# A change to a kernel

A Trainium2 kernel in raw Bass. Each change is traced through the code before it is run; then its result is given, and at the end why.

## The inputs

From the reference program:

~~~python
kernel_name = 'mk_vit_tower_cls_d1_tok_img1024_r4_618f38'
~~~

The reference program's inputs, by name, type and shape:

~~~text
x: float32 [32, 3, 96, 96]
cls_tok: float32 [1, 1, 256]
L0_tok_W: float32 [768, 256]
L0_tok_b: float32 [256]
L0_tok_cls_token: float32 [1, 1, 256]
L0_tok_pos_embedding: float32 [1, 37, 256]
L0_tok_gamma: float32 [256]
L0_tok_beta: float32 [256]
L0_attn_Wq: float32 [256, 512]
L0_attn_bq: float32 [512]
L0_attn_Wk: float32 [256, 512]
L0_attn_bk: float32 [512]
L0_attn_Wv: float32 [256, 512]
L0_attn_bv: float32 [512]
L0_attn_Wo: float32 [512, 256]
L0_attn_bo: float32 [256]
L0_attn_alpha: float32 [8, 64]
L0_attn_aug_param: float32 [1, 8, 64]
L0_attn_ln_scale: float32 [256]
L0_attn_ln_bias: float32 [256]
L0_ffn_wg: float32 [256, 8]
L0_ffn_w1: float32 [8, 256, 512]
L0_ffn_w3: float32 [8, 256, 512]
L0_ffn_w2: float32 [8, 512, 256]
~~~

## The kernel

This version passes the check below. Parts that the changes do not touch are left out, as marked.

~~~python
from contextlib import ExitStack
import concourse.bass as bass
from concourse import mybir
F32 = mybir.dt.float32
F16 = mybir.dt.float16
I32 = mybir.dt.int32
ALU = mybir.AluOpType
ACT = mybir.ActivationFunctionType
AX = mybir.AxisListType.X
P = 128
B = 32
C, SIDE, PATCH = 3, 96, 16
NPATCH = (SIDE // PATCH) ** 2
T = B * NPATCH
NSP = 2
S = NPATCH + NSP
E = 256
EK = E // P
D = C * PATCH * PATCH
DK = D // P
HEADS, HDIM = 8, 64
INNER = HEADS * HDIM
MK = INNER // P
NEXP = 8
HID = 512
HK = HID // P
CAP = 1024
TILES = T // P
SLOTS = TILES + 1
NCH = 3
TPC = TILES // NCH
CW = TPC * P
TC = NPATCH // NCH
COLS = NSP + T
SEG = TC + 1
BANK = 512
SX, SW, SY, SO, SXS, ST_ = 64.0, 256.0, 256.0, 64.0, 1024.0, 16.0
SA = 4096.0
SR = 128.0
TIE_BIG = 2048.0
BITS = 3
ROUNDS = 30 // BITS
NCAND = 2 ** BITS - 1
RAW = 3
K_ONES, K_W32, K_EARLIER, K_SAME, K_LOWER, K_SPEC = (i * P for i in range(6))
K_TRI = 6 * P
K_COEF = K_TRI + B
K_SPSEL = K_COEF + 2 * B
K_ID16 = K_SPSEL + 2
K_SPREAD = K_ID16 + P
K16 = K_SPREAD + INNER
R_BIAS, R_CLS, R_POS0 = NPATCH, NPATCH + 1, NPATCH + 2
RROWS = NPATCH + 3
K_IDENT = 0
K_BLK = K_IDENT + P
K_CHAN = K_BLK + MK * HEADS
K_WG = K_CHAN + 5 * MK
K32 = K_WG + EK * NEXP
V_GAMMA, V_BETA, V_BO, V_LNS, V_LNB = (i * E for i in range(5))
def slots_of(c):
    return list(range(0 if c == 0 else 1 + TPC * c, 1 + TPC * (c + 1)))
def col0(c):
    return 0 if c == 0 else NSP + CW * c
def width(c):
    return CW + (NSP if c == 0 else 0)
def slot_cols(s, c):
    if s == 0:
        return 0, NSP
    return (NSP if c == 0 else 0) + (s - 1 - TPC * c) * P, P
def vit_tower(nc, xT, cls_tok, tok_w, added, selectors, vectors, small, wqkv, wo, w13, w2, k16_in, cand_in,
              out_patch, out_spec):
    with ExitStack() as ctx:
        def sb(name, shape, dt=F32):
            return ctx.enter_context(nc.sbuf_tensor(name, shape, dt))
        def sem(name):
            return ctx.enter_context(nc.semaphore(name))
        bank = [ctx.enter_context(nc.psum_tensor(f"bank{i}", [P, BANK], F32)) for i in range(8)]
        raw_rows = nc.dram_tensor("raw_rows", (NEXP, T), F32, kind="Internal").ap()
        raw_rows_sp = nc.dram_tensor("raw_rows_sp", (NEXP, NSP), F32, kind="Internal").ap()
        score_rows = nc.dram_tensor("score_rows", (NEXP, T), F32, kind="Internal").ap()
        k16 = sb("k16", [P, K16], F16)
        k32 = sb("k32", [P, K32])
        cand = sb("cand", [P, ROUNDS, NCAND], I32)
        ident = k32[:, K_IDENT:K_IDENT + P]
        blk = k32[:, K_BLK:K_BLK + MK * HEADS].rearrange("p (m h) -> p m h", m=MK)
        bq, bk, bv, alpha, aug = (k32[:, K_CHAN + i * MK:K_CHAN + (i + 1) * MK] for i in range(5))
# ... lines 87 to 89 left out
        bk_s, v_scale, v_bias, decay, aug_h, ez = (sb(n, [P, MK]) for n in
                                                   ("bk_s", "v_scale", "v_bias", "decay", "aug_h", "ez"))
# ... lines 92 to 96 left out
        add_rows = sb("add_rows", [RROWS, E])
        add_hi, add_lo = sb("add_hi", [RROWS, E], F16), sb("add_lo", [RROWS, E], F16)
        WMAX = CW + NSP
# ... lines 100 to 105 left out
        qw = staged[:, n_tw:n_tw + n_qw]
        ow = staged[:, n_tw + n_qw:n_tw + n_qw + n_ow]
# ... lines 108 to 129 left out
        qwh, qwl = at([n_qw], F16), at([n_qw], F16)
        owh, owl = at([n_ow], F16), at([n_ow], F16)
# ... lines 132 to 137 left out
        def w13_of(w, par, which, k, m):
            o = (which * EK + k) * HID + m * P
            return w[:, par, o:o + P]
        def w2_of(w, par, m):
            o = 2 * EK * HID + m * E
            return w[:, par, o:o + E]
        def qkv_of(w, which, k, m):
            o = (which * EK + k) * INNER + m * P
            return w[:, o:o + P]
        H = sb("H", [P, SLOTS, E])
        Y = sb("Y", [P, SLOTS, E])
# ... lines 149 to 158 left out
        OUT = at([TILES, E])
        xh1, xl1 = at([EK, COLS], F16), at([EK, COLS], F16)
        at = region("odd_chunk", 4 * MK * WMAX)
        selector = at([SLOTS * P], F16)
# ... lines 163 to 186 left out
        SC = sb("SC", [P, SLOTS, NEXP])
        SM = sb("SM", [P, TILES, NEXP])
# ... lines 189 to 202 left out
        rows_sp = sb("rows_sp", [NEXP, NSP])
        h2sp = sb("h2sp", [P, EK, NSP])
        px_in = [sem(f"px_in{c}") for c in range(NCH)]
        tokw_in, added_in, cls_in, vec_in, k16_dma, small_in = (sem(n) for n in (
            "tokw_in", "added_in", "cls_in", "vec_in", "k16_dma", "small_in"))
        qw_in, ow_in = sem("qw_in"), sem("ow_in")
        ew_in = [sem("ew_in0"), sem("ew_in1")]
        sB_in = [sem("sB_in0"), sem("sB_in1")]
        rows_out, out_done = sem("rows_out"), sem("out_done")
        filled, added_hi, added_lo = sem("filled"), sem("added_hi"), sem("added_lo")
        logits_T_mm, logits_T_ready = sem("logits_T_mm"), sem("logits_T_ready")
        tokw_hi, qw_hi, ow_hi = sem("tokw_hi"), sem("qw_hi"), sem("ow_hi")
        tokw_lo, qw_lo, ow_lo = sem("tokw_lo"), sem("qw_lo"), sem("ow_lo")
# ... lines 216 to 223 left out
        chan_ready, chan_e = sem("chan_ready"), sem("chan_e")
# ... lines 225 to 248 left out
        class Steps:
            def __init__(self, eng, s):
                self.eng, self.s, self.n = eng, s, 0
            def did(self, ins):
                self.n += 1
                ins.then_inc(self.s, 1)
            def wait(self):
                self.eng.wait_ge(self.s, self.n)
            def then(self, ins):
                self.did(ins)
                self.wait()
        ORDER = """A0 B0 T0 A1 Q00 B1 Q01 Q02 A2 Q03 T1 S0 Q10 L0 B2 Q11 R0 Q12 P0 Q13 T2 S1 O0 Q20 L1 N0 Q21
                   R1 Q22 P1 Q23 G0 S2 O1 L2 X0 H00 N1 H01 R2 G1 H02 P2 H03 X1 D0 O2 H10 N2 H11 G2 H12 X2
                   H13""".split()
        WEIGHTS_AT = "Q20 Q21 R1 Q22 Q23 G0".split()
        NORMS = [({"A": 0, "B": 1, "O": 2, "N": 3}[x[0]], int(x[1])) for x in ORDER if x[0] in "ABON"]
        def norm_count(which, c):
            return NORMS.index((which, c)) + 1
        def before(stage, kinds):
            return sum(x[0] in kinds for x in ORDER[:ORDER.index(stage)])
        def slots_until(c):
            return slots_of(c)[-1] + 1
        def units(unit, loop):
            for j in range(2, NCH * RAW + 1):
                unit(j // NCH, j // NCH % 2, j % NCH)
            with loop(0, (NEXP - 1 - RAW) // 2) as pair:
                for i in range(2):
                    e, par = pair * 2 + (RAW + i), (RAW + i) % 2
                    unit(e, par, 1)
                    unit(e, par, 2)
                    unit(e + 1, 1 - par, 0)
            for c in (1, 2):
                unit(NEXP - 1, (NEXP - 1) % 2, c)
        def rounds_at(n):
            return [r for r in (n - 2 * HK,) if 0 <= r < ROUNDS]
        def token_pieces(static, e, i):
            if static and e == NEXP - 1:
                return []
            if static and e == 0:
                return [2 * (i - 9), 2 * (i - 9) + 1] if i >= 9 else []
            return [i - 4] if 4 <= i <= 9 else []
        def hidden_bank(static, e, i, which):
            if static and e == 0 and i < 2 * HK:
                return bank[(2, 6)[which]]
            if static and e < 2:
                return bank[5 + which]
            return bank[5 + (2 * i + which) % 3]
        TOK_PLACE = [(s // 2, s % 2) for s in range(SLOTS)]
        TOK_DONE = [max(s for s in range(SLOTS) if TOK_PLACE[s][0] == b_) + 1 for b_, _ in TOK_PLACE]
        def tok_out(s):
            b_, half = TOK_PLACE[s]
            return bank[b_][:, half * E:(half + 1) * E]
        def sums(i):
            return bank[(i + 1) // 2][:, (i + 1) % 2 * E:][:, 0:E]
        @block.sync
        def _(sp):
            sp.dma_start(tw, tok_w).then_inc(tokw_in, 16)
            for c in range(NCH):
                sp.dma_start(px[:, c], xT[:, c]).then_inc(px_in[c], 16)
                if c == 1:
                    sp.dma_start(vec[:], vectors.to_broadcast([P, 5 * E])).then_inc(vec_in, 16)
            sp.dma_start(qw, wqkv).then_inc(qw_in, 16)
            sp.dma_start(ow, wo).then_inc(ow_in, 16)
            def load_expert(e, par):
                sp.dma_start(wst[:, par, 0:2 * EK * HID], w13[e]).then_inc(ew_in[par], 16)
                sp.dma_start(wst[:, par, 2 * EK * HID:], w2[e]).then_inc(ew_in[par], 16)
            for s in (tokw_lo, tokw_hi, qw_lo, qw_hi, ow_lo, ow_hi):
                sp.wait_ge(s, 1)
            load_expert(0, 0)
            load_expert(1, 1)
            sp.wait_ge(raw_ready, 2)
            sp.dma_start(raw_rows.rearrange("e (s n) -> s e n", n=P), rows[0:TILES * NEXP, 0, :]
                         ).then_inc(rows_out, 16)
            sp.dma_start(raw_rows_sp, rows_sp[:]).then_inc(rows_out, 16)
            sp.wait_ge(rows_out, 32)
            for par in (1, 0):
                sp.dma_start(sB[:, par, NSP:], raw_rows[2 - par:3 - par, :].to_broadcast([P, T])
                             ).then_inc(sB_in[par], 16)
                sp.dma_start(sB[:, par, 0:NSP], raw_rows_sp[2 - par:3 - par, :].to_broadcast([P, NSP])
                             ).then_inc(sB_in[par], 16)
            def load_weights(e, par):
                sp.wait_ge(ew_lo, (e - 1) * 6)
                sp.dma_start(wst[:, par, 0:2 * EK * HID], w13[e]).then_inc(ew_in[par], 16)
                sp.dma_start(wst[:, par, 2 * EK * HID:], w2[e]).then_inc(ew_in[par], 16)
            load_weights(2, 0)
            load_weights(3, 1)
            sp.wait_ge(rows_ready, 1)
            sp.dma_start(score_rows.rearrange("e (s n) -> s e n", n=P), rows[0:TILES * NEXP, 1, :]
                         ).then_inc(rows_out, 16)
            sp.wait_ge(rows_out, 48)
            def load_scores(e, par):
                sp.wait_ge(xs_ready, (e - 2) * NCH)
                sp.dma_start(sB[:, par, NSP:], score_rows[bass.ds(e, 1), :].to_broadcast([P, T])
                             ).then_inc(sB_in[par], 16)
                sp.dma_start(sB[:, par, 0:NSP], raw_rows_sp[bass.ds(e, 1), :].to_broadcast([P, NSP])
                             ).then_inc(sB_in[par], 16)
            load_scores(3, 1)
            with sp.Fori(2, NEXP // 2) as pair:
                for par in range(2):
                    e = pair * 2 + par
                    load_weights(e, par)
                    load_scores(e, par)
            for i in range(TILES // 3):
                sp.wait_ge(out_ready, 3 * (i + 1))
                sp.dma_start(out_patch[:, 3 * i:3 * i + 3], OUT[:, 3 * i:3 * i + 3]).then_inc(out_done, 16)
            sp.wait_ge(osp_ready, 1)
            sp.dma_start(out_spec, osp).then_inc(out_done, 16)
            sp.wait_ge(out_done, 16 * (1 + TILES // 3))
        def y2T_bank(c, k):
            return bank[7] if c else bank[6 + k]
        @block.gpsimd
        def _(pool):
            G = nc.gpsimd
            steps = Steps(pool, pool_step)
            pool.dma_start(add_rows[:], added).then_inc(added_in, 16)
            pool.dma_start(selector[0:RROWS], selectors).then_inc(added_in, 16)
            pool.dma_start(k32[:], small).then_inc(small_in, 16)
            pool.dma_start(cls_sb[:], cls_tok).then_inc(cls_in, 16)
            pool.dma_start(k16[:], k16_in).then_inc(k16_dma, 16)
            pool.dma_start(cand[:], cand_in).then_inc(k16_dma, 16)
            G.memset(lo[:], 0).then_inc(filled, 1)
            G.memset(half32[:], SO / 2).then_inc(filled, 1)
            G.memset(zero16[:], 0.0).then_inc(filled, 1)
            G.memset(minus_half[:], -0.5).then_inc(filled, 1)
            G.memset(eps_of[0][:], 1e-5 * (SX * SW) ** 2).then_inc(filled, 1)
            G.memset(eps_of[1][:], 1e-6).then_inc(filled, 1)
            G.memset(eps_of[2][:], 1e-5).then_inc(filled, 1)
            pool.wait_ge(filled, 7)
            pool.wait_ge(vec_in, 16)
            def norm(which, c):
                ns = len(slots_of(c))
                m, r, b = mean[which][c], rstd[which][c], shift[which][c]
                pool.wait_ge(mean_ready, norm_count(which, c))
                steps.then(G.tensor_tensor(var_eps[:, 0:ns], m[:, 0:ns, 1], eps_of[(0, 2, 1, 2)[which]][:, 0:ns], ALU.add))
                steps.then(G.tensor_tensor(r[:, 0:ns], var_eps[:, 0:ns], minus_half[:, 0:ns], ALU.pow))
                if which % 2 == 0:
                    G.tensor_copy(var_eps[:, 0:ns], r[:, 0:ns]).then_inc(rstd_ready, 1)
                else:
                    steps.then(G.tensor_tensor(b[:, 0:ns], m[:, 0:ns, 0], r[:, 0:ns], ALU.mult))
                    G.tensor_scalar(b[:, 0:ns], b[:, 0:ns], -1.0, 0.0, ALU.mult, ALU.add).then_inc(rstd_ready, 1)
            def weights_hi(e, par):
                if isinstance(e, int):
                    pool.wait_ge(ew_in[par], 32 * (e // 2 + 1))
                else:
                    pool.wait_ge(ew_in[par], (e - par) * 16 + 32)
                    pool.sem_inc(pool_step, 1)
                G.tensor_scalar(wh[:, par], wst[:, par], SW, 0.0, ALU.mult, ALU.add).then_inc(ew_hi, 1)
            for stage in ORDER:
                c = int(stage[1])
                sl = slots_of(c)
                ns, s0, w = len(sl), sl[0], width(c)
                if stage[0] in "ABON":
                    norm({"A": 0, "B": 1, "O": 2, "N": 3}[stage[0]], c)
                elif stage[0] == "T":
                    pool.wait_ge(y_ready, slots_until(c))
                    G.tensor_tensor(H[:, s0:s0 + ns, :], H[:, s0:s0 + ns, :],
                                    lnb.unsqueeze(1).to_broadcast([P, ns, E]), ALU.add).then_inc(bias_in, 1)
                elif stage[0] == "P":
                    pool.wait_ge(sig_ready, c + 1)
                    for m in range(0, MK, 2 if c == NCH - 1 else 1):
                        pool.wait_ge(qs_ready, MK * c + m + 1)
                        G.tensor_tensor(qk_[c % 2][:, m, 0:w], qk_[c % 2][:, m, 0:w], th_[c % 2][:, m, 0:w],
                                        ALU.add).then_inc(o_ready, 1)
                if stage == "S1":
                    weights_hi(0, 0)
                if stage == "O1":
                    weights_hi(1, 1)
            def scaled_tokens(e, par):
                pool.wait_ge(sB_in[par], (32 * (e // 2) + (32 if par else 0)) if isinstance(e, int)
                             else (e - par) * 16 + (32 if par else 0))
                for c in range(NCH):
                    a, w = col0(c), width(c)
                    for k in range(EK):
                        ins = G.tensor_tensor(X32[:, k, a:a + w], y2T[:, k, a:a + w], sB[:, par, a:a + w],
                                              ALU.mult)
                    ins.then_inc(xs_ready, 1)
            def next_expert(e, par):
                pool.wait_ge(xs_hi, e * (NCH * EK))
                pool.wait_ge(xs_lo, e * (NCH * EK))
                scaled_tokens(e, par)
                pool.wait_ge(dn_mm, (e - 1) * NCH)
                weights_hi(e, par)
            pool.wait_ge(xs_hi, NCH * EK)
            pool.wait_ge(xs_lo, NCH * EK)
            scaled_tokens(1, 1)
            next_expert(2, 0)
# ... lines 435 to 439 left out
        def _(act):
            A = nc.scalar
            act.wait_ge(tokw_in, 16)
            A.activation(twh, tw, ACT.Copy, scale=SW).then_inc(tokw_hi, 1)
            act.wait_ge(added_in, 32)
            A.activation(add_hi[:], add_rows[:], ACT.Copy, scale=SR).then_inc(added_hi, 1)
            for c in range(NCH):
                act.wait_ge(px_in[c], 16)
                for k in (0, DK // 2):
                    A.activation(pxh[:, c, k:k + DK // 2], px[:, c, k:k + DK // 2], ACT.Copy, scale=SX
                                 ).then_inc(px_hi, 1)
            act.wait_ge(qw_in, 16)
            A.activation(qwh, qw, ACT.Copy, scale=SW).then_inc(qw_hi, 1)
            act.wait_ge(ow_in, 16)
            A.activation(owh, ow, ACT.Copy, scale=SW).then_inc(ow_hi, 1)
            act.wait_ge(small_in, 16)
            A.activation(ez[:], alpha, ACT.Tanh, scale=0.5).then_inc(chan_e, 1)
            act.wait_ge(filled, 7)
            def tokens_hi(par, piece):
                c, k = piece // EK, piece % EK
                a, w = col0(c), width(c)
                A.activation(xh[par][:, k, a:a + w], X32[:, k, a:a + w], ACT.Copy, scale=SXS).then_inc(xs_hi, 1)
            def hidden(e, par, c, m):
                static = isinstance(e, int)
# ... lines 464 to 468 left out
                A.activation(sg[:, m % 2, 0:w], hidden_bank(static, e, i, 0)[:, 0:w], ACT.Silu,
                             scale=1.0 / (SXS * SW)).then_inc(silu_ready, 1)
                for piece in token_pieces(static, e, i):
                    act.wait_ge(xs_ready, e * NCH + piece // EK + 1)
# ... lines 473 to 476 left out
                if not static or j >= 2:
                    act.wait_ge(dn_mm, j - 1)
                A.activation(Hh[:, (par + c) % 2, m, 0:w], Tt[:, m % 2, 0:w], ACT.Copy).then_inc(h_hi, 1)
                if static and n == 20:
                    act.wait_ge(rows_mm, 1)
                    A.activation(rows[0:TILES * NEXP, 1, :], bank[7][0:TILES * NEXP, 0:P], ACT.Copy
                                 ).then_inc(rows_ready, 1)
                    A.activation(asp[:], bank[7][:, P:P + 2 * NEXP].rearrange("p (t e) -> p t e", e=NEXP),
                                 ACT.Copy).then_inc(bank7_free, 1)
            for stage in ORDER:
                c, par = int(stage[1]), int(stage[1]) % 2
                w, sl = width(c), slots_of(c)
                ns, s0 = len(sl), sl[0]
                q, vp, th = q_[par], vp_[par], th_[par]
                if stage[0] in "BN":
                    which, done = (1, y_ready) if stage[0] == "B" else (3, y2_ready)
                    act.wait_ge(rstd_ready, norm_count(which, c))
                    for i, s in enumerate(sl):
                        A.activation(Y[:, s, :], H[:, s, :], ACT.Identity, bias=shift[which][c][:, i:i + 1],
                                     scale=rstd[which][c][:, i:i + 1]).then_inc(done, 1)
                elif stage[0] == "T":
                    for k in range(EK):
                        act.wait_ge(yT_mm, EK * c + k + 1)
                        if c:
                            act.wait_ge(v_mm, MK * c)
                        A.activation(yTh[:, k, 0:w], bank[6 + k][:, 0:w], ACT.Copy, scale=SY).then_inc(yT_hi, 1)
                elif stage[0] == "Q":
                    m = int(stage[2])
                    n = MK * c + m
                    if n == 0:
                        act.wait_ge(chan_ready, 1)
                        act.wait_ge(tok_mm, SLOTS)
                        act.wait_ge(px_lo, 2 * NCH)
# ... lines 510 to 569 left out
            def unit(e, par, c):
                for m in range(HK):
                    hidden(e, par, c, m)
            units(unit, act.Fori)
        @block.vector
        def _(dve):
            V = nc.vector
            steps = Steps(dve, dve_step)
            def low_half(out, src, scale, hi):
                return V.scalar_tensor_tensor(out=out, in0=src, scalar=scale, in1=hi, op0=ALU.mult,
                                              op1=ALU.subtract)
            def norm_stats(src, which, c):
                ns = len(slots_of(c))
                for i in range(ns):
                    steps.did(V.bn_stats(stats[:, i, :], src(i)))
                steps.wait()
                for i in range(ns):
                    ins = V.bn_aggr(mean[which][c][:, i, :], stats[:, i, :])
                ins.then_inc(mean_ready, 1)
                dve.wait_ge(mean_ready, norm_count(which, c))
            def softmax_front(logits, ns):
                steps.then(V.tensor_reduce(mx[:, 0:ns], logits, AX, ALU.max))
                return V.tensor_tensor(dd[:, 0:ns], logits, mx[:, 0:ns].unsqueeze(2).to_broadcast([P, ns, HEADS]),
                                       ALU.subtract)
            def softmax_back(out, ns):
                steps.then(V.tensor_reduce(sm[:, 0:ns], ex[:, 0:ns], AX, ALU.add))
                steps.then(V.reciprocal(sm[:, 0:ns], sm[:, 0:ns]))
                return V.tensor_tensor(out, ex[:, 0:ns], sm[:, 0:ns].unsqueeze(2).to_broadcast([P, ns, HEADS]),
                                       ALU.mult)
            def tokens_lo(par, piece):
                c, k = piece // EK, piece % EK
                a, w = col0(c), width(c)
                low_half(xl[par][:, k, a:a + w], X32[:, k, a:a + w], SXS, xh[par][:, k, a:a + w]
                         ).then_inc(xs_lo, 1)
            def weights_lo(par, i):
                a = i * HID
                low_half(wl[:, par, a:a + HID], wst[:, par, a:a + HID], SW, wh[:, par, a:a + HID]
                         ).then_inc(ew_lo, 1)
            dve.wait_ge(tokw_hi, 1)
            low_half(twl, tw, SW, twh).then_inc(tokw_lo, 1)
            dve.wait_ge(added_hi, 1)
            low_half(add_lo[:], add_rows[:], SR, add_hi[:]).then_inc(added_lo, 1)
            for c in range(NCH):
                for i in range(2):
                    k = i * (DK // 2)
                    dve.wait_ge(px_hi, 2 * c + i + 1)
                    low_half(pxl[:, c, k:k + DK // 2], px[:, c, k:k + DK // 2], SX, pxh[:, c, k:k + DK // 2]
                             ).then_inc(px_lo, 1)
            dve.wait_ge(qw_hi, 1)
            low_half(qwl, qw, SW, qwh).then_inc(qw_lo, 1)
            dve.wait_ge(chan_e, 1)
            steps.then(V.tensor_scalar(decay[:], ez[:], 0.5, 0.5, ALU.mult, ALU.add))
            steps.then(V.tensor_scalar(ez[:], ez[:], -0.5, 0.5, ALU.mult, ALU.add))
            steps.did(V.tensor_scalar(v_scale[:], ez[:], 1.0 / (SY * SW * SA), None, ALU.mult))
            steps.did(V.scalar_tensor_tensor(out=v_bias[:], in0=ez[:], scalar=1.0 / SA, in1=bv,
                                             op0=ALU.mult, op1=ALU.mult))
            steps.did(V.tensor_scalar(bk_s[:], bk, SY * SW, None, ALU.mult))
            V.tensor_scalar(aug_h[:], aug, 0.5, None, ALU.mult).then_inc(chan_ready, 1)
            def find_ties():
                cut = lo[:].bitcast(F32).unsqueeze(1).to_broadcast([P, SLOTS, NEXP])
                steps.did(V.tensor_tensor(gt[:], SC[:], cut, ALU.is_gt))
                steps.then(V.tensor_tensor(eq[:], SC[:], cut, ALU.is_equal))
                with nc.allow_low_precision(reason="a count up to nine: exact in float16"):
                    V.tensor_reduce(esum[:], eq[:, 1:].rearrange("p s e -> p e s"), AX, ALU.add
                                    ).then_inc(tie_ready, 1)
            def find_special_ties():
                dve.wait_ge(tie_ready, 1)
                tri = k16[:, K_TRI:K_TRI + B]
                coef = k16[:, K_COEF:K_COEF + 2 * B].rearrange("p (b t) -> p b t", t=2)
                for t in range(2):
                    V.tensor_tensor(tri_e[:, :, t], tri.unsqueeze(2).to_broadcast([P, B, NEXP]),
                                    esum[:].unsqueeze(1).to_broadcast([P, B, NEXP]), ALU.mult)
                    ins = V.tensor_tensor(sp_e[:, :, t], coef[:, :, t:t + 1].to_broadcast([P, B, NEXP]),
                                          eq[:, 0:1].to_broadcast([P, B, NEXP]), ALU.mult)
                ins.then_inc(tie_ready, 1)
# ... lines 645 to 660 left out
            def copy_special_ranks():
                dve.wait_ge(rank_sp_mm, 1)
                V.tensor_copy(rank_sp, bank[7][:, :].rearrange("p (b t e) -> p b t e", b=B, t=2)
                              ).then_inc(rank_sp_read, 1)
            def take_specials():
                dve.wait_ge(bank7_free, 1)
                dve.wait_ge(rank_sp_read, 1)
                for t in range(2):
                    steps.did(V.tensor_tensor(msp[:, :, t], rank_sp[:, :, t], asp[:, t:t + 1].to_broadcast([P, B, NEXP]),
                                              ALU.is_lt))
            def sum_tile(e, i):
                if i in (0, 3, 5):
                    last = {0: 1, 3: 2, 5: 3}[i]
                    dve.wait_ge(dn_mm, NCH * (NEXP - 1 if e is None else e) + last)
                    steps.wait()
                src = sums(i)
# ... lines 677 to 683 left out
                else:
                    ins = V.scalar_tensor_tensor(out=dst, in0=src, scalar=1.0 / (ST_ * SW), in1=dst,
                                                 op0=ALU.mult, op1=ALU.add)
                ins.then_inc(out_ready if e is None else sums_read, 1)
            def special_sums(first, count, done):
                spec = bank[0][:, 0:EK * NEXP * NSP].rearrange("p (k e t) -> p k e t", k=EK, e=NEXP)
                V.tensor_scalar(ysp[:, :, first:first + count], spec[:, :, first:first + count], 1.0 / (ST_ * SW),
                                None, ALU.mult).then_inc(done, 1)
            def beside(n):
                for r in rounds_at(n):
                    round_back(r)
                    if r + 1 < ROUNDS:
                        round_front(r + 1)
                if n == 17:
                    find_ties()
                    find_special_ties()
                if n == 18:
                    take()
                if n == 19:
                    copy_special_ranks()
                if n == 21:
                    take_specials()
                for e, at_ in ((0, {18: (0, 2), 19: (2, 3), 20: (3, 5), 21: (5, 7), 22: (7, 9)}),
                               (1, {22: (0, 2), 23: (2, 3), 24: (3, 5), 28: (5, 7), 29: (7, 9)}),
                               (2, {32: (0, 2), 33: (2, 3), 36: (3, 5), 39: (5, 9)})):
                    if n in at_:
                        for i in range(*at_[n]):
                            sum_tile(e, i)
                            if i == 0:
                                special_sums(e, 1, sums_read)
            def round_front(r):
                steps.then(V.tensor_tensor(mid[:], lo[:].unsqueeze(1).to_broadcast([P, NCAND, NEXP]),
                                           cand[:, r].unsqueeze(2).to_broadcast([P, NCAND, NEXP]), ALU.bitwise_or))
                V.tensor_tensor(ge[:].rearrange("p s c e -> p c s e"),
                                SC[:].unsqueeze(1).to_broadcast([P, NCAND, SLOTS, NEXP]),
                                mid[:].bitcast(F32).unsqueeze(2).to_broadcast([P, NCAND, SLOTS, NEXP]),
                                ALU.is_ge).then_inc(ge_ready, 1)
            def round_back(r):
                dve.wait_ge(count_mm, r + 1)
                V.tensor_scalar(fl[:], bank[7][:, 0:NCAND * NEXP].rearrange("p (c e) -> p c e", e=NEXP),
                                float(CAP), 2.0 ** (BITS * (ROUNDS - 1 - r)), ALU.is_ge, ALU.mult
                                ).then_inc(flags_read, 1)
                dve.wait_ge(flags_read, r + 1)
                with nc.allow_low_precision(reason="a few equal powers of two: exact in int32"):
                    steps.then(V.tensor_reduce(inc[:], fl[:].rearrange("p c e -> p e c"), AX, ALU.add))
                steps.then(V.tensor_tensor(lo[:], lo[:], inc[:], ALU.bitwise_or))
            def hidden(e, par, c, m):
# ... lines 731 to 737 left out
                V.scalar_tensor_tensor(out=Tt[:, m % 2, 0:w], in0=hidden_bank(static, e, i, 1)[:, 0:w],
                                       scalar=ST_ / (SXS * SW), in1=sg[:, m % 2, 0:w], op0=ALU.mult,
                                       op1=ALU.mult).then_inc(t_ready, 1)
                pieces = token_pieces(static, e, i)
                for piece in pieces:
                    dve.wait_ge(xs_hi, (e + 1) * (NCH * EK) + piece + 1)
                    tokens_lo(1 - par, piece)
# ... lines 745 to 753 left out
                    beside(n)
            for stage in ORDER:
                c, par = int(stage[1]), int(stage[1]) % 2
                w, sl = width(c), slots_of(c)
                ns, s0 = len(sl), sl[0]
                q, qk, vp, th = q_[par], qk_[par], vp_[par], th_[par]
                if stage[0] == "A":
                    dve.wait_ge(tok_mm, max(TOK_DONE[s] for s in sl))
                    norm_stats(lambda i: tok_out(s0 + i), 0, c)
                elif stage[0] == "B":
                    dve.wait_ge(vec_in, 16)
                    for i, s in enumerate(sl):
                        V.scalar_tensor_tensor(out=H[:, s, :], in0=tok_out(s), scalar=mean[0][c][:, i, 0:1],
# ... lines 767 to 774 left out
                    if c == 0:
                        dve.wait_ge(cls_in, 16)
                        steps.then(V.tensor_copy(H[0:1, 0, :], cls_sb[0:1, :]))
                    norm_stats(lambda i: H[:, s0 + i, :], 1, c)
                elif stage[0] == "T":
                    for k in range(EK):
                        dve.wait_ge(yT_hi, EK * c + k + 1)
                        low_half(yTl[:, k, 0:w], bank[6 + k][:, 0:w], SY, yTh[:, k, 0:w]).then_inc(yT_lo, 1)
                elif stage[0] == "Q":
                    m = int(stage[2])
                    n = MK * c + m
                    if n == 1:
                        dve.wait_ge(ow_hi, 1)
                        low_half(owl, ow, SW, owh).then_inc(ow_lo, 1)
                    dve.wait_ge(k_mm, n + 1)
                    dve.wait_ge(q_read, n + 1)
                    if c == 2 and m == 0:
                        dve.wait_ge(o_lo, 1)
                    V.scalar_tensor_tensor(out=qk[:, m, 0:w], in0=bank[1][:, 0:w], scalar=bk_s[:, m:m + 1],
                                           in1=q[:, m, 0:w], op0=ALU.add, op1=ALU.mult).then_inc(qk_ready, 1)
                    if n == 2:
                        steps.then(V.tensor_copy(DECs, decay[:].unsqueeze(2).unsqueeze(3)
                                                 .to_broadcast([P, MK, B, SEG])))
                        steps.did(V.memset(DECs[:, :, :, 0], 0.0))
                elif stage[0] == "L":
# ... lines 800 to 804 left out
                    steps.then(V.tensor_scalar(attn_hl[:, 0:ns, 0], attn[:, 0:ns], SA, None, ALU.mult))
                    low_half(attn_hl[:, 0:ns, 1], attn[:, 0:ns], SA, attn_hl[:, 0:ns, 0]).then_inc(attn_ready, 1)
                elif stage[0] == "R":
                    off = NSP if c == 0 else 0
# ... lines 809 to 892 left out
            def unit(e, par, c):
                for m in range(HK):
                    hidden(e, par, c, m)
# ... lines 896 to 914 left out
        def _(pe):
            mm = nc.tensor.matmul
            def cut_products(out, pairs, start=True, stop=True, free=False):
                for i, ((ah, al), (bh, bl)) in enumerate(pairs):
                    mm(out, ah, bh, start=start and i == 0, stop=False, skip_group_check=free)
                    mm(out, ah, bl, start=False, stop=False, skip_group_check=free)
                    ins = mm(out, al, bh, start=False, stop=stop and i == len(pairs) - 1,
                             skip_group_check=free)
                return ins
            def const(at_):
                return k16[:, at_:at_ + P]
            def count(r):
                if r:
                    pe.wait_ge(flags_read, r)
                else:
                    pe.wait_ge(raw_ready, 3)
                pe.wait_ge(ge_ready, r + 1)
                for s in range(SLOTS):
                    ins = mm(bank[7][:, 0:NCAND * NEXP], const(K_ONES) if s else const(K_W32),
                             ge[:, s].rearrange("p c e -> p (c e)"), start=s == 0, stop=s == SLOTS - 1)
                ins.then_inc(count_mm, 1)
            def beside(n):
                if n == 18:
                    pe.wait_ge(tie_ready, 1)
                    pe.wait_ge(flags_read, ROUNDS)
                    for s in range(SLOTS):
                        mm(bank[7][:, 0:NEXP], const(K_ONES) if s else const(K_W32), gt[:, s], start=s == 0,
                           stop=s == SLOTS - 1)
                    rank = bank[7][:, 128:128 + TILES * NEXP]
                    mm(rank, const(K_EARLIER), esum[:].unsqueeze(1).to_broadcast([P, TILES, NEXP]), start=True,
                       stop=False)
                    for s in range(1, TILES):
                        mm(bank[7][:, 128 + s * NEXP:128 + TILES * NEXP], const(K_SAME),
                           eq[:, s:s + 1].to_broadcast([P, TILES - s, NEXP]), start=False, stop=False)
                    mm(rank, const(K_LOWER), eq[:, 1:].rearrange("p s e -> p (s e)"), start=False, stop=False)
                    mm(rank, const(K_SPEC), eq[:, 0:1].to_broadcast([P, TILES, NEXP]), start=False, stop=True
                       ).then_inc(rank_mm, 1)
                if n == 19:
                    pe.wait_ge(tie_ready, 2)
                    pe.wait_ge(rank_read, 1)
                    mm(bank[7][:, :], const(K_ONES), tri_e.rearrange("p b t e -> p (b t e)"), start=True,
                       stop=False)
                    mm(bank[7][:, :], const(K_ONES), sp_e.rearrange("p b t e -> p (b t e)"), start=False,
                       stop=True).then_inc(rank_sp_mm, 1)
                if n == 20:
                    pe.wait_ge(rank_sp_read, 1)
                    pe.wait_ge(sm_ready, 1)
                    nc.tensor.transpose(bank[7][0:TILES * NEXP, 0:P], SM[:].rearrange("p s e -> p (s e)"), ident)
                    mm(bank[7][:, P:P + 2 * NEXP], const(K_ONES), allow_sp[:].rearrange("p t e -> p (t e)"),
                       start=True, stop=True).then_inc(rows_mm, 1)
            ZEROED = [(0, 1), (2, 3), (4,)]
            def zero_sums(banks):
                for b_ in banks:
                    mm(bank[b_][:, :], zero16[:], k16[:, 0:BANK], start=True, stop=False,
                       skip_group_check=True)
# ... lines 970 to 1003 left out
            def hidden(e, par, c, m):
# ... lines 1005 to 1021 left out
                for which, done in ((0, g_mm), (1, u_mm)):
# ... lines 1023 to 1032 left out
                                 [((w13_of(wh, par, which, k, m), w13_of(wl, par, which, k, m)),
                                   (xh[par][:, k, a:a + w], xl[par][:, k, a:a + w])) for k in range(EK)]
                                 ).then_inc(done, 1)
                    if which == 0 and static and e < 2:
                        for r in rounds_at(n):
                            count(r)
                if static:
                    beside(n)
            def bank5_free(stage):
                for kind, read, each in (("S", logits_T_ready, 1), ("L", logit_sub, 1), ("R", attn_T_ready, 1),
                                         ("G", gate_sub, 1), ("X", x0_ready, EK)):
                    if before(stage, kind):
                        pe.wait_ge(read, each * before(stage, kind))
            pe.wait_ge(tokw_lo, 1)
            pe.wait_ge(added_lo, 1)
            for c in range(NCH):
                pe.wait_ge(px_lo, 2 * (c + 1))
                for s in slots_of(c):
# ... lines 1051 to 1059 left out
                    ins.then_inc(tok_mm, 1)
            pe.wait_ge(small_in, 16)
            for stage in ORDER:
                c, par = int(stage[1]), int(stage[1]) % 2
                w, sl = width(c), slots_of(c)
                ns, s0 = len(sl), sl[0]
                if stage[0] == "T":
                    for k in range(EK):
# ... lines 1068 to 1077 left out
                elif stage[0] == "Q":
                    m = int(stage[2])
                    n = MK * c + m
                    if n == 0:
                        pe.wait_ge(qw_lo, 1)
                        pe.wait_ge(tok_read, TOK_DONE[3])
                    pe.wait_ge(yT_lo, EK * (c + 1))
                    for which, done, free in ((0, q_mm, q_read), (1, k_mm, qk_ready), (2, v_mm, v_read)):
                        if n:
                            pe.wait_ge(free, n)
                        elif which == 2:
                            pe.wait_ge(tok_read, TOK_DONE[5])
                        cut_products(bank[which][:, 0:w],
                                     [((qkv_of(qwh, which, k, m), qkv_of(qwl, which, k, m)),
# ... lines 1092 to 1179 left out
            def unit(e, par, c):
                for m in range(HK):
                    hidden(e, par, c, m)
                if c:
                    down(e, par, c - 1)
                else:
                    down(e - 1, 1 - par, NCH - 1)
                if isinstance(e, int) and (e, c) == (RAW, 0):
                    pe.wait_ge(sums_read, RAW * (TILES + 1))
                    zero_sums(range(5))
            units(unit, pe.Fori)
            down(NEXP - 1, (NEXP - 1) % 2, NCH - 1)
def shape_constants():
# ... lines 1193 to 1195 left out
    k16 = np.zeros((P, K16), np.float16)
# ... lines 1197 to 1211 left out
    k16[0, K_SPSEL] = k16[1, K_SPSEL + 1] = 1
    selectors = np.zeros((RROWS, SLOTS, P), np.float16)
    for s in range(1, SLOTS):
        selectors[p // B + (P // B) * (s - 1), s, p] = SX * SW / SR
        selectors[R_BIAS, s] = SX * SW / SR
    selectors[R_CLS:R_POS0 + 1, 0, 1] = SX * SW / SR
    k32 = np.zeros((P, K32), np.float32)
# ... lines 1219 to 1223 left out
    cand = np.tile(((np.arange(NCAND) + 1)[None, :] << step[:, None])[None], (P, 1, 1)).astype(np.int32)
    return k16, k32, cand, selectors.reshape(RROWS, -1)
def kernel(x, cls_tok, L0_tok_W, L0_tok_b, L0_tok_cls_token, L0_tok_pos_embedding, L0_tok_gamma, L0_tok_beta,
# ... lines 1227 to 1232 left out
    def rows(w, k):
        w = np.asarray(w)
        return w.reshape(k, P, -1).transpose(1, 0, 2)
    def channels(*vs):
        return np.stack([np.asarray(v).reshape(MK, P).T for v in vs], 1)
    g = SIDE // PATCH
    px = np.asarray(x).reshape(B, C, g, PATCH, g, PATCH).transpose(1, 3, 5, 2, 4, 0).reshape(D, T)
    k16, k32, cand, selectors = shape_constants()
# ... lines 1241 to 1250 left out
        added=np.concatenate([pos[1:], np.asarray(L0_tok_b).reshape(1, E),
                              np.asarray(L0_tok_cls_token).reshape(1, E), pos[0:1]]),
        vectors=np.concatenate([np.asarray(v) for v in (L0_tok_gamma, L0_tok_beta, L0_attn_bo,
                                                        L0_attn_ln_scale, L0_attn_ln_bias)]).reshape(1, -1),
        small=k32, wqkv=np.stack([rows(w, EK) for w in (L0_attn_Wq, L0_attn_Wk, L0_attn_Wv)], 1).reshape(P, -1),
# ... lines 1256 to 1259 left out
    for name, a in ins.items():
        a = np.ascontiguousarray(a)
        arrays[name] = a
        args[name] = nc.dram_tensor(name, a.shape, mybir.dt.from_np(a.dtype), kind="ExternalInput").ap()
    args["out_patch"] = nc.dram_tensor("out_patch", (P, TILES, E), F32, kind="ExternalOutput").ap()
    args["out_spec"] = nc.dram_tensor("out_spec", (P, EK, NSP, B), F32, kind="ExternalOutput").ap()
# ... lines 1266 to 1272 left out
~~~

## The check

Each version is built for the chip and then run in the instruction-level simulator with its race detector on. The run must end, and the outputs must be finite and agree with the reference within bounds. A version can fail by a data race, a semaphore race, a deadlock, NaN or inf, wrong values, a read of memory that it has not written, or a refusal by the build. The simulator fills memory that was never written with NaN and refuses most reads of bytes that still belong to an earlier tile.

## Change 1, to the kernel above

~~~diff
--- before.py
+++ after.py
@@ -257,9 +257,9 @@
             def then(self, ins):
                 self.did(ins)
                 self.wait()
-        ORDER = """A0 B0 T0 A1 Q00 B1 Q01 Q02 A2 Q03 T1 S0 Q10 L0 B2 Q11 R0 Q12 P0 Q13 T2 S1 O0 Q20 L1 N0 Q21
-                   R1 Q22 P1 Q23 G0 S2 O1 L2 X0 H00 N1 H01 R2 G1 H02 P2 H03 X1 D0 O2 H10 N2 H11 G2 H12 X2
-                   H13""".split()
+        ORDER = """A0 W0 B0 W1 T0 W2 Q00 A1 B1 W3 Q01 A2 Q02 Q03 T1 S0 Q10 L0 B2 Q11 R0 Q12 P0 Q13 T2 S1 O0
+                   Q20 L1 N0 Q21 R1 Q22 P1 Q23 G0 S2 O1 L2 X0 H00 N1 H01 R2 G1 H02 P2 H03 X1 D0 O2 H10 N2
+                   H11 G2 H12 X2 H13""".split()
         WEIGHTS_AT = "Q20 Q21 R1 Q22 Q23 G0".split()
         NORMS = [({"A": 0, "B": 1, "O": 2, "N": 3}[x[0]], int(x[1])) for x in ORDER if x[0] in "ABON"]
         def norm_count(which, c):
@@ -305,15 +305,23 @@
             sp.dma_start(tw, tok_w).then_inc(tokw_in, 16)
             for c in range(NCH):
                 sp.dma_start(px[:, c], xT[:, c]).then_inc(px_in[c], 16)
+                if c == 0:
+                    sp.dma_start(add_rows[:], added).then_inc(added_in, 16)
+                    sp.dma_start(selector[0:RROWS], selectors).then_inc(added_in, 16)
                 if c == 1:
                     sp.dma_start(vec[:], vectors.to_broadcast([P, 5 * E])).then_inc(vec_in, 16)
             sp.dma_start(qw, wqkv).then_inc(qw_in, 16)
+            sp.dma_start(k32[:], small).then_inc(small_in, 16)
             sp.dma_start(ow, wo).then_inc(ow_in, 16)
+            sp.dma_start(k16[:], k16_in).then_inc(k16_dma, 16)
+            sp.dma_start(cand[:], cand_in).then_inc(k16_dma, 16)
             def load_expert(e, par):
                 sp.dma_start(wst[:, par, 0:2 * EK * HID], w13[e]).then_inc(ew_in[par], 16)
                 sp.dma_start(wst[:, par, 2 * EK * HID:], w2[e]).then_inc(ew_in[par], 16)
-            for s in (tokw_lo, tokw_hi, qw_lo, qw_hi, ow_lo, ow_hi):
+            for s in (tokw_lo, tokw_hi, ow_lo, ow_hi):
                 sp.wait_ge(s, 1)
+            for s in (qw_lo, qw_hi):
+                sp.wait_ge(s, 3)
             load_expert(0, 0)
             load_expert(1, 1)
             sp.wait_ge(raw_ready, 2)
@@ -360,12 +368,7 @@
         def _(pool):
             G = nc.gpsimd
             steps = Steps(pool, pool_step)
-            pool.dma_start(add_rows[:], added).then_inc(added_in, 16)
-            pool.dma_start(selector[0:RROWS], selectors).then_inc(added_in, 16)
-            pool.dma_start(k32[:], small).then_inc(small_in, 16)
             pool.dma_start(cls_sb[:], cls_tok).then_inc(cls_in, 16)
-            pool.dma_start(k16[:], k16_in).then_inc(k16_dma, 16)
-            pool.dma_start(cand[:], cand_in).then_inc(k16_dma, 16)
             G.memset(lo[:], 0).then_inc(filled, 1)
             G.memset(half32[:], SO / 2).then_inc(filled, 1)
             G.memset(zero16[:], 0.0).then_inc(filled, 1)
@@ -395,6 +398,8 @@
                 G.tensor_scalar(wh[:, par], wst[:, par], SW, 0.0, ALU.mult, ALU.add).then_inc(ew_hi, 1)
             for stage in ORDER:
                 c = int(stage[1])
+                if stage[0] == "W":
+                    continue
                 sl = slots_of(c)
                 ns, s0, w = len(sl), sl[0], width(c)
                 if stage[0] in "ABON":
@@ -441,15 +446,19 @@
             A = nc.scalar
             act.wait_ge(tokw_in, 16)
             A.activation(twh, tw, ACT.Copy, scale=SW).then_inc(tokw_hi, 1)
-            act.wait_ge(added_in, 32)
-            A.activation(add_hi[:], add_rows[:], ACT.Copy, scale=SR).then_inc(added_hi, 1)
             for c in range(NCH):
                 act.wait_ge(px_in[c], 16)
                 for k in (0, DK // 2):
                     A.activation(pxh[:, c, k:k + DK // 2], px[:, c, k:k + DK // 2], ACT.Copy, scale=SX
                                  ).then_inc(px_hi, 1)
+                if c == 0:
+                    act.wait_ge(added_in, 16)
+                    A.activation(add_hi[:], add_rows[:], ACT.Copy, scale=SR).then_inc(added_hi, 1)
             act.wait_ge(qw_in, 16)
-            A.activation(qwh, qw, ACT.Copy, scale=SW).then_inc(qw_hi, 1)
+            for i in range(3):
+                a = i * EK * INNER
+                A.activation(qwh[:, a:a + EK * INNER], qw[:, a:a + EK * INNER], ACT.Copy, scale=SW
+                             ).then_inc(qw_hi, 1)
             act.wait_ge(ow_in, 16)
             A.activation(owh, ow, ACT.Copy, scale=SW).then_inc(ow_hi, 1)
             act.wait_ge(small_in, 16)
@@ -485,7 +494,7 @@
                                  ACT.Copy).then_inc(bank7_free, 1)
             for stage in ORDER:
                 c, par = int(stage[1]), int(stage[1]) % 2
-                w, sl = width(c), slots_of(c)
+                w, sl = width(c), slots_of(min(c, NCH - 1))
                 ns, s0 = len(sl), sl[0]
                 q, vp, th = q_[par], vp_[par], th_[par]
                 if stage[0] in "BN":
@@ -607,24 +616,15 @@
                          ).then_inc(ew_lo, 1)
             dve.wait_ge(tokw_hi, 1)
             low_half(twl, tw, SW, twh).then_inc(tokw_lo, 1)
-            dve.wait_ge(added_hi, 1)
-            low_half(add_lo[:], add_rows[:], SR, add_hi[:]).then_inc(added_lo, 1)
             for c in range(NCH):
                 for i in range(2):
                     k = i * (DK // 2)
                     dve.wait_ge(px_hi, 2 * c + i + 1)
                     low_half(pxl[:, c, k:k + DK // 2], px[:, c, k:k + DK // 2], SX, pxh[:, c, k:k + DK // 2]
                              ).then_inc(px_lo, 1)
-            dve.wait_ge(qw_hi, 1)
-            low_half(qwl, qw, SW, qwh).then_inc(qw_lo, 1)
-            dve.wait_ge(chan_e, 1)
-            steps.then(V.tensor_scalar(decay[:], ez[:], 0.5, 0.5, ALU.mult, ALU.add))
-            steps.then(V.tensor_scalar(ez[:], ez[:], -0.5, 0.5, ALU.mult, ALU.add))
-            steps.did(V.tensor_scalar(v_scale[:], ez[:], 1.0 / (SY * SW * SA), None, ALU.mult))
-            steps.did(V.scalar_tensor_tensor(out=v_bias[:], in0=ez[:], scalar=1.0 / SA, in1=bv,
-                                             op0=ALU.mult, op1=ALU.mult))
-            steps.did(V.tensor_scalar(bk_s[:], bk, SY * SW, None, ALU.mult))
-            V.tensor_scalar(aug_h[:], aug, 0.5, None, ALU.mult).then_inc(chan_ready, 1)
+                if c == 0:
+                    dve.wait_ge(added_hi, 1)
+                    low_half(add_lo[:], add_rows[:], SR, add_hi[:]).then_inc(added_lo, 1)
             def find_ties():
                 cut = lo[:].bitcast(F32).unsqueeze(1).to_broadcast([P, SLOTS, NEXP])
                 steps.did(V.tensor_tensor(gt[:], SC[:], cut, ALU.is_gt))
@@ -690,10 +690,6 @@
                 V.tensor_scalar(ysp[:, :, first:first + count], spec[:, :, first:first + count], 1.0 / (ST_ * SW),
                                 None, ALU.mult).then_inc(done, 1)
             def beside(n):
-                for r in rounds_at(n):
-                    round_back(r)
-                    if r + 1 < ROUNDS:
-                        round_front(r + 1)
                 if n == 17:
                     find_ties()
                     find_special_ties()
@@ -738,6 +734,11 @@
                 V.scalar_tensor_tensor(out=Tt[:, m % 2, 0:w], in0=hidden_bank(static, e, i, 1)[:, 0:w],
                                        scalar=ST_ / (SXS * SW), in1=sg[:, m % 2, 0:w], op0=ALU.mult,
                                        op1=ALU.mult).then_inc(t_ready, 1)
+                if static:
+                    for r in rounds_at(n):
+                        round_back(r)
+                        if r + 1 < ROUNDS:
+                            round_front(r + 1)
                 pieces = token_pieces(static, e, i)
                 for piece in pieces:
                     dve.wait_ge(xs_hi, (e + 1) * (NCH * EK) + piece + 1)
@@ -754,10 +755,27 @@
                     beside(n)
             for stage in ORDER:
                 c, par = int(stage[1]), int(stage[1]) % 2
-                w, sl = width(c), slots_of(c)
+                w, sl = width(c), slots_of(min(c, NCH - 1))
                 ns, s0 = len(sl), sl[0]
                 q, qk, vp, th = q_[par], qk_[par], vp_[par], th_[par]
-                if stage[0] == "A":
+                if stage == "W3":
+                    dve.wait_ge(ow_hi, 1)
+                    low_half(owl, ow, SW, owh).then_inc(ow_lo, 1)
+                elif stage[0] == "W":
+                    a = c * EK * INNER
+                    dve.wait_ge(qw_hi, c + 1)
+                    low_half(qwl[:, a:a + EK * INNER], qw[:, a:a + EK * INNER], SW, qwh[:, a:a + EK * INNER]
+                             ).then_inc(qw_lo, 1)
+                    if c == 0:
+                        dve.wait_ge(chan_e, 1)
+                        steps.then(V.tensor_scalar(decay[:], ez[:], 0.5, 0.5, ALU.mult, ALU.add))
+                        steps.then(V.tensor_scalar(ez[:], ez[:], -0.5, 0.5, ALU.mult, ALU.add))
+                        steps.did(V.tensor_scalar(v_scale[:], ez[:], 1.0 / (SY * SW * SA), None, ALU.mult))
+                        steps.did(V.scalar_tensor_tensor(out=v_bias[:], in0=ez[:], scalar=1.0 / SA, in1=bv,
+                                                         op0=ALU.mult, op1=ALU.mult))
+                        steps.did(V.tensor_scalar(bk_s[:], bk, SY * SW, None, ALU.mult))
+                        V.tensor_scalar(aug_h[:], aug, 0.5, None, ALU.mult).then_inc(chan_ready, 1)
+                elif stage[0] == "A":
                     dve.wait_ge(tok_mm, max(TOK_DONE[s] for s in sl))
                     norm_stats(lambda i: tok_out(s0 + i), 0, c)
                 elif stage[0] == "B":
@@ -783,9 +801,6 @@
                 elif stage[0] == "Q":
                     m = int(stage[2])
                     n = MK * c + m
-                    if n == 1:
-                        dve.wait_ge(ow_hi, 1)
-                        low_half(owl, ow, SW, owh).then_inc(ow_lo, 1)
                     dve.wait_ge(k_mm, n + 1)
                     dve.wait_ge(q_read, n + 1)
                     if c == 2 and m == 0:
@@ -1033,10 +1048,9 @@
                                  [((w13_of(wh, par, which, k, m), w13_of(wl, par, which, k, m)),
                                    (xh[par][:, k, a:a + w], xl[par][:, k, a:a + w])) for k in range(EK)]
                                  ).then_inc(done, 1)
-                    if which == 0 and static and e < 2:
-                        for r in rounds_at(n):
-                            count(r)
                 if static:
+                    for r in rounds_at(n):
+                        count(r)
                     beside(n)
             def bank5_free(stage):
                 for kind, read, each in (("S", logits_T_ready, 1), ("L", logit_sub, 1), ("R", attn_T_ready, 1),
@@ -1044,6 +1058,7 @@
                     if before(stage, kind):
                         pe.wait_ge(read, each * before(stage, kind))
             pe.wait_ge(tokw_lo, 1)
+            pe.wait_ge(added_in, 32)
             pe.wait_ge(added_lo, 1)
             for c in range(NCH):
                 pe.wait_ge(px_lo, 2 * (c + 1))
@@ -1061,7 +1076,7 @@
             pe.wait_ge(small_in, 16)
             for stage in ORDER:
                 c, par = int(stage[1]), int(stage[1]) % 2
-                w, sl = width(c), slots_of(c)
+                w, sl = width(c), slots_of(min(c, NCH - 1))
                 ns, s0 = len(sl), sl[0]
                 if stage[0] == "T":
                     for k in range(EK):
@@ -1079,13 +1094,14 @@
                     m = int(stage[2])
                     n = MK * c + m
                     if n == 0:
-                        pe.wait_ge(qw_lo, 1)
                         pe.wait_ge(tok_read, TOK_DONE[3])
                     pe.wait_ge(yT_lo, EK * (c + 1))
                     for which, done, free in ((0, q_mm, q_read), (1, k_mm, qk_ready), (2, v_mm, v_read)):
                         if n:
                             pe.wait_ge(free, n)
-                        elif which == 2:
+                        else:
+                            pe.wait_ge(qw_lo, which + 1)
+                        if n == 0 and which == 2:
                             pe.wait_ge(tok_read, TOK_DONE[5])
                         cut_products(bank[which][:, 0:w],
                                      [((qkv_of(qwh, which, k, m), qkv_of(qwl, which, k, m)),
~~~

### Trace

1. The diff in order, without judgement.
 - `ORDER` gains `W0 W1 W2 W3`, and A1 shifts against Q00 and A2 against Q02.
 - SP: the DMAs of `add_rows`, `selector` (both on `added_in`), `k32`, `k16` and `cand` move here from Pool. The SP waits on `qw_lo`/`qw_hi` become 3.
 - Pool: those five DMAs go, and W stages are skipped.
 - ACT: the `add_hi` conversion moves behind chunk 0 and waits `added_in` 16 instead of 32. `qwh` is made in three pieces, each incrementing `qw_hi`.
 - ACT, DVE and PE: `slots_of(min(c, NCH - 1))`.
 - DVE: `add_lo` moves behind chunk 0. The `qwl` and channel work goes to W0 to W2, `owl` to W3, and the rounds move from `beside` to just after `t_ready`.
 - PE: `count(r)` follows both hidden products. There is a new wait `added_in` 32, and `qw_lo` is awaited per operand.

2. `ORDER` and the W stages. With NCH = 3, W3 gives c = 3.
 - `slots_of(3)` is guarded to `slots_of(2)` on three engines, and Pool does `continue` before `slots_of(c)`. `width(3)` is CW, and `par` is 1.
 - `NORMS` takes only letters of "ABON". Its sequence A0 B0 A1 B1 A2 is unchanged in relative order, so `norm_count` keeps its values.
 - `"T"`, `"Q"` and the other printed branches ignore W. Branches among the left-out lines cannot be checked.

3. `qw` in thirds. Is each third the operand that PE reads?
 - `qkv_of` uses `o = (which * EK + k) * INNER + m * P`. With EK = 2 and INNER = 512, operand 0 spans 0 to 1023, operand 1 spans 1024 to 2047, and operand 2 spans 2048 to 3071.
 - ACT and DVE use `a = i * EK * INNER` and `a = c * EK * INNER`: 0, 1024, 2048, each 1024 long. They match.
 - At n = 0, PE waits `qw_lo` 1, 2 and 3 before operands 0, 1 and 2. DVE writes each low third after `qw_hi` c + 1, so the high third is covered too.
 - Later n follow in PE order. SP refills `wst` only after 3 of both counts, whether or not the regions alias. This closes at `pe.wait_ge(qw_lo, which + 1)`.

4. Can the W work stall the pipeline?
 - DVE at W0 waits `qw_hi` 1 and `chan_e`. ACT makes both before its `ORDER` loop, needing only `px_in`, `added_in`, `qw_in`, `ow_in`, `small_in` and `filled`.
 - SP issues all those input DMAs before its first wait, and the `filled` memsets come from Pool without waiting on DVE.
 - ACT at Q00 waits `chan_ready` 1, made at W0, which precedes Q00 on DVE. W3 precedes Q01, and `ow_hi` is already made before ACT's loop. No cycle appears.
 - The channel operands `bk`, `bv` and `aug` in `k32` are reached through `chan_e`, which ACT issues after `small_in` 16.

5. The rounds. Round r is met at n = r + 8, so n runs from 8 to 17.
 - n = 8: PE issues both hidden products, then `count(0)`. DVE does `t_ready`, then `round_back(0)`, which waits `count_mm` 1, then `round_front(1)`.
 - n = 9: `count(1)` waits `flags_read` 1 and `ge_ready` 2, both made at DVE's n = 8.
 - n = 17: `round_back(9)` still precedes `find_ties()`, as `beside(n)` comes later in `hidden`.
 - Hidden banks for these e are 2/6 or 5/6, while counts use bank 7. The dropped `e < 2` matters only if n = 8..17 reaches e = 2. Twelve hidden steps per expert put n = 17 in e = 1, taking n as the running index, whose definition is left out. No stall appears.

6. The moved input DMAs. `k16`, `cand` and `k32` keep their semaphores and totals (32 for `k16_dma`, 16 for `small_in`). They target SBUF from DRAM, which SP may do. The consumers of `k16_dma` are among the left-out lines.

7. `added_in`. The incrementing lines are
 `sp.dma_start(add_rows[:], added).then_inc(added_in, 16)` and
 `sp.dma_start(selector[0:RROWS], selectors).then_inc(added_in, 16)`,
 issued back to back with no wait between. The new reader on ACT is `act.wait_ge(added_in, 16)`, followed at once by the activation that reads `add_rows[:]`. Formerly the wait was 32.
 - Does 16 mean that `add_rows` landed? The semaphore ends at 32, so 16 is an intermediate value of two transfers.
 - Both transfers have RROWS = NPATCH + 3 = 39 rows. By the Trainium skill's DMA page, k is the largest divisor up to 16 of the slowest dimension, here 13 if the access patterns keep 39 outermost. HWDGE then posts the remaining 3 from the sequencer immediately, without data.
 - Value 16 can thus be made of 3 + 3 immediate posts plus 10 engine completions from either transfer, with some engines of `add_rows` still writing.

8. Could one queue order save it? Both DMAs come from SP. The DMA page states that completion is not FIFO per issuing engine, and that two DMAs in flight sharing one semaphore can let a wait for the first one's count pass before its data has landed. Issue order gives nothing here.
 - Does another wait cover ACT? `px_in[0]` belongs to the DMA issued before `add_rows`, so it says nothing about it.
 - PE's `pe.wait_ge(added_in, 32)` protects `selector`, but it comes on another engine after ACT has read.
 - DVE's `low_half(add_lo[:], add_rows[:], ...)` depends on `added_hi`, so it inherits the same gap.
 - This does not close: the wait for 16 can be met by increments of different DMAs.

9. Comparison with the other shared DMA semaphores. `rows_out` is awaited at 32 before the third DMA is issued, then at 48. `ew_in[par]` and `sB_in[par]` are awaited at multiples of 32 for a pair, and `out_done` at its full total. Only `added_in` at 16 is a threshold inside a pair in flight.

10. Weighing. The thirds, the W stages and the moved rounds close on the printed lines. The one fault is `act.wait_ge(added_in, 16)`, met near the start of the run. The ambiguity exists on every schedule, since both DMAs are issued without a wait between them. Stale `add_rows` data is its possible consequence, but the ambiguous wait itself is the primary fault. The forecast is a refusal for a semaphore race on `added_in`.

Verdict before the run: it fails with a semaphore race (chance of passing: 9 in 100).

### Result

The version failed with a semaphore race.

~~~text
SemaphoreRace: Activation (I-391) waits for semaphore $104 added_in >= 16, which can be met by SP (I-54) (incremented it to 16) and also by SP (I-55) (incremented it to 32): on hardware the wait may pass after either.
~~~

## Trying a fix

Steps 7 and 8 found this fault. `added_in` ($104) `>= 16` on Activation (I-391) can be met by either SP transfer, I-54 or I-55 (`add_rows` or `selector`). A semaphore for `selector` alone keeps the early ACT wait; waiting for 32 would undo it.

~~~diff
--- before.py
+++ after.py
@@ -206,4 +206,5 @@
         tokw_in, added_in, cls_in, vec_in, k16_dma, small_in = (sem(n) for n in (
             "tokw_in", "added_in", "cls_in", "vec_in", "k16_dma", "small_in"))
+        selector_in = sem("selector_in")
         qw_in, ow_in = sem("qw_in"), sem("ow_in")
         ew_in = [sem("ew_in0"), sem("ew_in1")]
@@ -308,5 +309,5 @@
                 if c == 0:
                     sp.dma_start(add_rows[:], added).then_inc(added_in, 16)
-                    sp.dma_start(selector[0:RROWS], selectors).then_inc(added_in, 16)
+                    sp.dma_start(selector[0:RROWS], selectors).then_inc(selector_in, 16)
                 if c == 1:
                     sp.dma_start(vec[:], vectors.to_broadcast([P, 5 * E])).then_inc(vec_in, 16)
@@ -1059,5 +1060,5 @@
                         pe.wait_ge(read, each * before(stage, kind))
             pe.wait_ge(tokw_lo, 1)
-            pe.wait_ge(added_in, 32)
+            pe.wait_ge(selector_in, 16)
             pe.wait_ge(added_lo, 1)
             for c in range(NCH):
~~~

`added_in` now reaches 16 only through the `add_rows` transfer, and `selector_in` only through `selector`, so each printed wait needs its one full transfer. PE still waits for `selector`, and reaches `add_hi` and `add_lo` through `added_lo`. One more semaphore is a small risk. A left-out wait on `added_in`, or a second fault in the new stage order that the first one hid, is the larger risk, though the printed orders show no cycle. Chance of passing: 87 in 100.

The patched version passed the check.

The pass bears out that the shared count was the fault the check met, and that the patched code hides no second one from it; the patched version was not run on a chip. The patch cures the fault: ACT still starts without waiting for `selector`, PE still waits for it, and nothing of the change is given up. The printed lines show no other threshold inside a pair in flight; readers of `k16_dma` are left out.

## Why change 1 failed

The deciding rule is on the Trainium skill's DMA page: completion is not FIFO per issuing engine, and two DMAs in flight on one semaphore can together satisfy a wait meant for the first. Before the change both increments were shared as well, but ACT waited for 32, the full total of the pair.

A chip could be harmed: by that page, ACT may convert `add_rows` bytes that have not landed. The stale result itself was not run.

The trace in hindsight. The forecast was right. Step 7 decided it, by setting the wait of 16 against two increments that total 32; step 8 closed off queue order as a defence. The count of 13 engines keeps the trace's condition that 39 stays outermost.

Two side remarks are inexact, without effect on the forecast. Step 4 leaves `tokw_in` out of what ACT needs before `qw_hi` and `chan_e`, and lists `filled`, which ACT awaits only after `chan_e`; SP issues the `tokw_in` DMA first, so nothing stalls. Step 8 places PE's wait for `added_in` 32 after ACT's read, but no printed line orders the two; the wait does not gate ACT in either order.

Step 5 rested on the left-out definition of n, and step 6, with the "only" of step 9, on left-out readers of `k16_dma`. The patched version keeps the W stages, the thirds and the moved rounds, so the check found no fault there; the failing message alone does not test them.

To carry over. When a change lowers a wait on a semaphore that more than one DMA increments, look at each increment that the new threshold no longer counts. It must be ordered after the wait, or after the increments that the wait counts. Where it is ordered after neither, wait for the total that includes it, or give that transfer its own semaphore.
